# A change to a kernel

A Trainium2 kernel in raw Bass. Each change is traced through the code before it is run; then its result is given, and at the end why.

## The inputs

The reference program's inputs, by name, type and shape:

~~~text
x: float32 [128, 64, 128]
adj: float32 [64, 64]
L0_gnn_W1: float32 [128, 128]
L0_gnn_b1: float32 [128]
L0_gnn_W2: float32 [128, 128]
L0_gnn_b2: float32 [128]
L0_ffn_router_w: float32 [8, 128]
L0_ffn_w1: float32 [8, 341, 128]
L0_ffn_w2: float32 [8, 128, 341]
L0_ffn_w3: float32 [8, 341, 128]
L1_gnn_W1: float32 [256, 128]
L1_gnn_b1: float32 [256]
L1_gnn_g1: float32 [256]
L1_gnn_be1: float32 [256]
L1_gnn_W2: float32 [128, 256]
L1_gnn_b2: float32 [128]
L1_gnn_g2: float32 [128]
L1_gnn_be2: float32 [128]
L1_ffn_Wr: float32 [128, 8]
L1_ffn_W1s: float32 [128, 512]
L1_ffn_b1s: float32 [512]
L1_ffn_W2s: float32 [512, 128]
L1_ffn_b2s: float32 [128]
L1_ffn_W1p: float32 [8, 128, 512]
L1_ffn_b1p: float32 [8, 512]
L1_ffn_W2p: float32 [8, 512, 128]
L1_ffn_b2p: float32 [8, 128]
~~~

## The kernel

This version passes the check below. Parts that the changes do not touch are left out, as marked.

~~~python
import numpy as np
import concourse.bass as bass
from concourse import mybir
from contextlib import ExitStack
F32 = mybir.dt.float32
I32 = mybir.dt.int32
U32 = mybir.dt.uint32
ALU = mybir.AluOpType
ACT = mybir.ActivationFunctionType
AX = mybir.AxisListType
N = 64
P = 128
D = 128
STEPS = N - 2
HALF = N // 2
POINTS = (16, 28, 28)
MOST = max(POINTS)
PASSES = len(POINTS)
REFINE = 3
BIG = 1e15
ND, NP, NA = 12, 6, 5
LEVELS = 6
EARLY_SUMS = 108
SCALE_AT = 9
LATE_SUMS = 2 * N + 1 - EARLY_SUMS
C_ID = 0
C_ONE = C_ID + P
C_LOW = C_ONE + P
C_FLIP = C_LOW + N
C_PAIR = C_FLIP + N
C_GRID = C_PAIR + P
C_PT = C_GRID + POINTS[0]
C_DOWN = C_PT + MOST
C_J = C_DOWN + N
C_THR = C_J + 1
C_COLS = C_THR + N
def constants():
    c = np.zeros((P, C_COLS), np.float32)
    i = np.arange(P)
    c[:, C_ID:C_ID + P] = np.eye(P)
# ... lines 41 to 51 left out
    def __init__(self, eng, sem):
        self.eng, self.sem, self.n = eng, sem, 0
    def inc(self, ins):
        self.n += 1
        ins.then_inc(self.sem, 1)
        return self.n
    def chain(self, ins):
        self.eng.wait_ge(self.sem, self.inc(ins))
        return self.n
class Events:
    MADE = dict(
# ... lines 63 to 71 left out
    def __init__(self, S):
        self.sem = {name: S(f"eig_{engine}_event") for engine, names in self.MADE.items() for name in names}
        self.place = {name: i + 1 for names in self.MADE.values() for i, name in enumerate(names)}
    def on(self, name):
        return self.sem[name], 1
    def at(self, name):
        return self.sem[name], self.place[name]
def eig_memory(sb, wide):
    m = {}
    for name, shape in dict(
        A=[N, N], AT=[P, N], rowsum=[P, 4], dinv=[P, 4], dd=[P, N], L=[N, N], H=[N, N],
        Ah=[P, N], QT=[N, N], Q=[N, N], c=[N, 8], AI=[N, 2 * N],
        T=[N, N], QA=[N, N], B=[N, N], VR=[N, N], VRT=[N, N], hjunk=[N, N], SS=[N, N], VV=[N, N], YY=[N, N], F=[N, N],
        PA=[N, N], PAT=[N, N], PB=[N, N], PBT=[N, N], WA=[N, N], WB=[N, N], YTN=[N, N],
        TB=[P, N], EB=[P, N], NE2=[P, N], lim=[P, 8], xs=[P, MOST], RC=[P, MOST], cnt=[P, MOST], below=[N, P],
        JX=[P, MOST], SG=[P, 4 * MOST],
        TX1=[P, N], PV1=[P, N],
        PVC=[P, N], DM=[N, N], g=[N, N], g2=[N, N], onehot=[N, N], rf=[N, N], rb=[N, N], zf=[N, N], zb=[N, N],
        Z=[N, N], ZT=[N, N], sq=[N, N], zc=[N, 8],
        X=[N, N], XT=[N, N], R=[N, N], AX=[N, N], LD=[N, N], den=[N, N], num=[N, N], E0=[N, N], mask=[N, N], GR=[N, N], sq2=[N, N], den2=[N, N], inv=[N, N], NEB=[N, N], picks=[N, 2], chosen=[P, MOST],
        W=[N, N], sg=[N, 12], sc=[N, 24], UT2=[N, P],
    ).items():
        m[name] = sb("eg_" + name, shape)
    size = HALF * MOST
    m["picks"] = m["picks"].bitcast(U32)
# ... lines 97 to 102 left out
def at_step(k):
    trailing = N - 1 - k
    return trailing, trailing - 1
def tridiagonal_vector(nc, dve, S, E, C, m, ps):
    V, c, SS = nc.vector, m["c"], m["SS"]
    hd, hp, ha = S("hh_dve"), S("hh_pe"), S("hh_act")
    A = m["AI"][:, N:2 * N]
# ... lines 110 to 115 left out
        def done(n):
            dve.wait_ge(hd, k * ND + n)
# ... lines 118 to 150 left out
def tridiagonal_tensor(nc, pe, S, E, C, m, ps):
    T = nc.tensor
    hd, hp = S("hh_dve"), S("hh_pe")
    A = m["AI"][:, N:2 * N]
# ... lines 155 to 157 left out
        def from_column(out, rows, col, rhs):
            T.matmul(out, A[0:rows, col:col + 1].to_broadcast([rows, N]), rhs, start=True, stop=True).then_inc(hp, 1)
# ... lines 160 to 169 left out
def tridiagonal_scalar(nc, act, S, E, C, m, ps, t):
    F = nc.scalar
# ... lines 172 to 194 left out
def basis_tensor(nc, pe, S, E, C, m, ps):
    T = nc.tensor
# ... lines 197 to 233 left out
CHAIN = 2 + 4 * (HALF - 1)
def sect_at(p):
    return sum(CHAIN + (10 if n == 0 else 8 if n + 1 < PASSES else 6) for n in range(p))
def sections_vector(nc, dve, S, E, C, m, ps, t, rest):
    V = nc.vector
    TB, NE2, lim = m["TB"], m["NE2"], m["lim"]
    sect = S("sect_dve")
    for p, points in enumerate(POINTS):
        done = [sect_at(p)]
        TX, PV = m["TX"][p], m["PV"][p]
        xs, RC, JX, cnt = (m[n][:, 0:points] for n in ("xs", "RC", "JX", "cnt"))
        def link(ins):
            done[0] += 1
            ins.then_inc(sect, 1)
            dve.wait_ge(sect, done[0])
        places = C[:, C_PT:C_PT + points] if p else C[:, C_GRID:C_GRID + points]
        link(V.tensor_scalar(xs, places, lim[:, 4:5], lim[:, 3:4], ALU.mult, ALU.add))
        if p:
            dve.wait_ge(S("sect_sign"), p * HALF)
        link(V.tensor_tensor(TX, TB[:, 0:HALF].unsqueeze(2).to_broadcast([P, HALF, points]),
                             xs.unsqueeze(1).to_broadcast([P, HALF, points]), ALU.subtract))
        last = TX[:, 0, :]
        halves = (slice(0, points // 2), slice(points // 2, points))
        def step(ins):
            done[0] += 1
            ins.then_inc(sect, 1)
        for i in range(1, HALF):
# ... lines 261 to 269 left out
            if p == 1 and i == SCALE_AT:
                first_norm_scale(nc, dve, rest, S, E, t)
        dve.wait_ge(sect, done[0])
        link(V.reciprocal(RC[0:N, :], last[0:N, :]))
# ... lines 274 to 295 left out
def sections_scalar(nc, act, S, E, m, t):
    SG = m["SG"].rearrange("p (w q) -> p w q", w=4)
# ... lines 298 to 315 left out
def sections_tensor(nc, pe, S, E, C, m, ps):
    T = nc.tensor
    pair = C[:, C_PAIR:C_PAIR + P]
    SG = m["SG"].rearrange("p (w q) -> p w q", w=4)
# ... lines 320 to 334 left out
def eig_vector(nc, dve, S, E, C, m, ps, t, rest):
    UB, UTB, AHB = t["UB"], t["UTB"], t["AHB"]
    V = nc.vector
# ... lines 338 to 340 left out
    A, AT = m["A"], m["AT"]
# ... lines 342 to 386 left out
    SS, AI, F = m["SS"], m["AI"], m["F"]
# ... lines 388 to 417 left out
    ch(V.tensor_scalar(lim[:, 4:5], lim[:, 2:3], 2.0 / (N * POINTS[0] + 1), None, ALU.mult))
    sections_vector(nc, dve, S, E, C, m, ps, t, rest)
    TX, PV, RC = m["TX1"], m["PV1"], m["RC"]
    points = POINTS[-1]
# ... lines 422 to 425 left out
    a = own.inc(V.copy_predicated(m["PICK"], m["chosen"].unsqueeze(1).to_broadcast([P, HALF - 1, points]),
                                  m["PV"][-1][:, 1:HALF, :]))
    V.scalar_tensor_tensor(out=m["JX"][:, 0:points], in0=m["xs"][:, 0:points], scalar=1.0, in1=RC[:, 0:points], op0=ALU.mult,
                           op1=ALU.mult, accum_out=lim[:, 6:7]).then_inc(*E.on("lam_ready"))
    dve.wait_ge(own.sem, a)
# ... lines 431 to 440 left out
    DF, DM, NEB = m["PVC"][0:N, :], m["DM"], m["NEB"]
# ... lines 442 to 467 left out
    Z = m["Z"]
# ... lines 469 to 478 left out
    cuts, after = slice(15, 48, 16), slice(16, 49, 16)
# ... lines 480 to 569 left out
def eig_tensor(nc, pe, S, E, C, m, ps):
    T = nc.tensor
    ident, ones, flip = C[0:N, C_ID:C_ID + N], C[0:N, C_ONE:C_ONE + P], C[0:N, C_FLIP:C_FLIP + N]
    twice = C[0:N, C_PAIR:C_PAIR + P]
    def mm(out, lhsT, rhs):
        return T.matmul(out, lhsT, rhs, start=True, stop=True)
# ... lines 576 to 616 left out
    pe.wait_ge(*E.at(f"x_ready{REFINE}"))
    mm(ps[0][0:N, 0:N], m["X"][:, :], m["Q"][:, :]).then_inc(*E.on("w_ready"))
    pe.wait_ge(*E.at("ut_ready"))
    mm(ps[1][:, 0:N], m["UT2"][:, :], ident).then_inc(*E.on("blocks_ready"))
    mm(ps[2][:, 0:N], twice, m["UT2"][:, 0:N]).then_inc(*E.on("turned_blocks_ready"))
def eig_pool(nc, pool, S, m):
    pool.wait_ge(S("sect_dve"), sect_at(1))
    nc.gpsimd.memset(m["PICK"], 0.0).then_inc(S("sect_blank"), 1)
def eig_scalar(nc, act, S, E, C, m, ps, t):
    act.wait_ge(S("const_in"), 16)
    act.wait_ge(*E.at("deg_ready"))
    act.wait_ge(S("eig_dve"), 1)
    nc.scalar.activation(m["c"][:, 2:4], m["c"][:, 0:2], ACT.Sqrt).then_inc(*E.on("deg_root"))
    tridiagonal_scalar(nc, act, S, E, C, m, ps, t)
    basis_scalar(nc, act, S, E, m, ps)
    sections_scalar(nc, act, S, E, m, t)
    act.wait_ge(*E.at("znorm2"))
    nc.scalar.activation(m["zc"][:, 3:4], m["zc"][:, 2:3], ACT.Sqrt).then_inc(*E.on("znorm"))
    act.wait_ge(*E.at("turned_blocks_ready"))
    nc.scalar.copy(t["UTB"][0:N, 0:N], ps[2][0:N, 0:N]).then_inc(S("ut_half"), 1)
    nc.scalar.copy(t["UTB"][N:P, N:P], ps[2][N:P, 0:N]).then_inc(*E.on("ut_blocks"))
TILES = 16
PAIRS = 4
TOK = PAIRS * P
E8 = 8
HID0 = 341
CH0 = [(0, 128), (128, 128), (256, 85)]
CH1 = 4
EPS = 1e-5
GQ = 8
GROUPS = N // GQ
GT = GQ // PAIRS
TS = 256
TOKENS = TILES * TOK
NT = (2 * TOKENS + E8 * (TS - 1)) // TS
CAP = TOKENS + TS
ROW = P + 2
NOWHERE = 1 << 20
WB = (2 * HID0 + 3 * P, 2 * CH1 * P + CH1)
WST = (WB[0], WB[1] + P)
WSH = 2 * CH1 * P + CH1 + P
CHUNKS = (3, CH1)
BLOCKS = 10
SPLIT = (True, True)
PURE = -(-(TOKENS - E8 * (TS - 1)) // TS)
FIRSTS = (TOKENS + E8 * (TS - 1)) // TS
EARLY = 54
RING = 18
EACH = 8
ZERO = E8 * CAP * ROW // (P * BLOCKS)
K_TRI = 0
K_W8 = K_TRI + P
K_RESET = K_W8 + E8 * GQ
K_CARRY = K_RESET + 2 * E8 * GQ
K_BASE = K_CARRY + E8
K_IOTA = K_BASE + E8
K_J = K_IOTA + 32
K_J256 = K_J + 1
K_R2 = K_J256 + 1
K_OFF = K_R2 + 2
K_COLS = K_OFF + E8
def route_constants():
    c = np.zeros((P, K_COLS), np.float32)
    i = np.arange(P)
    c[:, K_TRI:K_TRI + P] = i[:, None] < i[None, :]
    c[:, K_W8:K_W8 + E8 * GQ] = np.repeat(E8 - np.arange(E8), GQ)
    c[:, K_RESET:K_RESET + 2 * E8 * GQ] = np.tile(np.arange(GQ) > 0, 2 * E8)
    c[0, K_CARRY:K_CARRY + E8] = CAP * np.arange(E8)
    c[:, K_BASE:K_BASE + E8] = CAP * np.arange(E8)
    c[:, K_IOTA:K_IOTA + 32] = TS * np.arange(32)
    c[:, K_J] = i
    c[:, K_J256] = TS * i
    c[:, K_R2] = 2 * i
    c[:, K_R2 + 1] = 2 * i + 1
    c[:, K_OFF:K_OFF + E8] = np.arange(E8)
    return c
SM = {}
def small_layout():
    at = 0
    for name, n in dict(w1g0=P, w2g0=P, b1g0=1, wr0=E8, wr1=E8, w1g1=2 * P, b1g1=2, w2g1=2 * P, b2g1=1, g1=2, be1=2,
                        g2=1, be2=1, b2row=TOK).items():
        SM[name] = (at, at + n)
        at += n
    return at
SMALL = small_layout()
def group(ap):
    return ap.rearrange("p (e q) -> p q e", e=E8)
def by_expert(ap):
    return ap.rearrange("p (e q) -> p e q", q=GQ)
def per_q(ap):
    return ap.unsqueeze(2).to_broadcast([P, GQ, E8])
ROUTED = dict(lg=TILES, lg_free=GROUPS, carried=GROUPS, rank=GROUPS, slots=2 * GROUPS, shift=GROUPS, gap=GROUPS, exp=2 * GROUPS,
              picked=GROUPS, gates=GROUPS, total=1, limits=1, limit_row=1, first=1)
SENT = [16 * N if split else 32 * N for split in SPLIT]
def due(s, lag):
    g, rest = divmod(s - lag, GT)
    return [g] if rest == 0 and 0 <= g < GROUPS else []
class Router:
    def __init__(self, nc, S, K, t, ps, layer):
        self.nc, self.S, self.K, self.t, self.layer = nc, S, K, t, layer
        self.split = SPLIT[layer]
        self.ways = 2 if self.split else 1
        self.lg, self.rank = ps[5][:, 0:E8 * GQ], ps[7][:, 0:self.ways * E8 * GQ]
        self.total, self.limit = ps[5][:, 256:256 + self.ways * E8], ps[5][:, 272:272 + NT]
    def s(self, name):
        return self.S(f"route_{name}")
    def past(self, name, n):
        return ROUTED[name] * self.layer + n
    def logits(self, pe, tile, xT):
        g = tile // GT
        if tile % GT == 0 and g >= 1:
            pe.wait_ge(self.s("lg_free"), self.past("lg_free", g))
        for q in range(PAIRS):
            at = (tile % GT) * PAIRS + q
            ins = self.nc.tensor.matmul(group(self.lg)[:, at, :], xT[:, q * P:(q + 1) * P],
                                        self.t[f"wr{self.layer}"], start=True, stop=True)
        ins.then_inc(self.s("lg"), 1)
# ... lines 734 to 767 left out
    def marks(self):
        r = self.t["rt"]
        return r["o"] if self.split else r["s"]
    def exp(self, act, g):
        s, c = self.s, self.t["rc"]
        if self.layer == 0:
            act.wait_ge(s("shift"), self.past("shift", g + 1))
            self.nc.scalar.activation(self.t["rt"]["x"], self.t["rt"]["x"], ACT.Exp).then_inc(s("exp"), 1)
        act.wait_ge(s("gap"), self.past("gap", g + 1))
        self.nc.scalar.activation(c["e2"], c["d"], ACT.Exp).then_inc(s("exp"), 1)
    def count(self, pe, g):
        T, r = self.nc.tensor, self.t["rt"]
        ones = self.t["ones"]
        pe.wait_ge(self.s("picked"), self.past("picked", g + 1))
        if g >= 1:
            pe.wait_ge(self.s("slots"), self.past("slots", 2 * g))
        T.matmul(self.rank, self.K[:, K_TRI:K_TRI + P], self.marks(), start=True, stop=False)
        T.matmul(self.rank, ones, r["e"][:, 0:self.ways * E8 * GQ], start=False, stop=True).then_inc(self.s("rank"), 1)
# ... lines 786 to 798 left out
    def gates(self, dve, own, g):
# ... lines 800 to 809 left out
        own.chain(V.reciprocal(c["m1"], c["mx"]))
        V.tensor_copy(self.t["pay"][:, qs, P + 1], c["m1"]).then_inc(own.sem, 1); own.n += 1
        own.chain(V.tensor_tensor(self.t["gate2"][:, qs], c["m1"], c["e2"], ALU.mult))
        V.nop().then_inc(s("gates"), 1)
    def scatter(self, pool, g, xs, ready):
        pool.wait_ge(self.s("slots"), self.past("slots", 2 * (g + 1)))
        pool.wait_ge(self.s("gates"), self.past("gates", g + 1))
        ready(g)
        for q in range(g * GQ, (g + 1) * GQ):
            self.send(q, 0, xs).then_inc(self.s("sent"), 16)
    def mark_second(self, pool):
        self.all_sent(pool)
        self.nc.gpsimd.iota(self.t["payi"][:, :, P], pattern=[[1, N]], base=TOKENS, channel_multiplier=N
                            ).then_inc(self.s("marked"), 1)
        self.nc.gpsimd.tensor_copy(self.t["pay"][:, :, P + 1], self.t["gate2"]).then_inc(self.s("marked"), 1)
        pool.wait_ge(self.s("marked"), 2 * (self.layer + 1))
    def send(self, q, k, xs):
        return self.nc.gpsimd.indirect_dma_start(
            out=xs, out_offset=bass.IndirectOffsetOnAxis(ap=self.t["slot"][:, k, q:q + 1], axis=0),
            in_=self.t["pay"][:, q, :], in_offset=None, bounds_check=E8 * CAP - 1, oob_is_err=False)
    def all_sent(self, eng):
        eng.wait_ge(self.s("sent"), sum(SENT[:self.layer + 1]))
    def table(self, dve, own):
        V, K, c, S, s = self.nc.vector, self.K, self.t["rc"], self.S, self.s
# ... lines 834 to 838 left out
        def by_part(ap):
            return ap.rearrange("p (k e) -> p k e", e=E8)
        def each_part(ap):
            return ap.unsqueeze(1).to_broadcast([P, parts, E8])
# ... lines 843 to 883 left out
    def real_rows(self, dve, own):
        V, K, s = self.nc.vector, self.K, self.s
        dve.wait_ge(s("limit_row"), self.past("limit_row", 1))
        for h in range(2):
            own.chain(V.tensor_scalar(self.t["real"][:, :, h], self.limit, K[:, K_R2 + h:K_R2 + h + 1],
                                      None, ALU.is_gt))
    def second_slots(self, own, ahead, base, step, look):
        V, second = self.nc.vector, self.t["second"]
        look = look.rearrange("p (q e) -> p q e", e=E8)
        own.inc(V.tensor_copy(step[:, 0:1], ahead[:, 0:1]))
        own.inc(V.tensor_tensor(step[:, 1:E8], ahead[:, 1:E8], ahead[:, 0:E8 - 1], ALU.subtract))
        own.chain(V.tensor_tensor(look, second.unsqueeze(2).to_broadcast([P, N, E8]),
                                  base.unsqueeze(1).to_broadcast([P, N, E8]), ALU.is_ge))
        own.chain(V.tensor_tensor(look, look, step.unsqueeze(1).to_broadcast([P, N, E8]), ALU.mult))
        own.chain(V.tensor_reduce(self.t["after"], look, AX.X, ALU.add))
        V.tensor_tensor(self.t["slot"][:, 1, :], second, self.t["after"], ALU.add).then_inc(self.s("second"), 1)
    def sum_counts(self, pe):
        s = self.s
        pe.wait_ge(s("carried"), self.past("carried", GROUPS))
        self.nc.tensor.matmul(self.total, self.t["ones"], self.t["carry"][:, GROUPS, :], start=True,
                              stop=True).then_inc(s("total"), 1)
    def spread_limits(self, pe):
        s = self.s
        pe.wait_ge(s("limits"), self.past("limits", 1))
        self.nc.tensor.matmul(self.limit, self.t["ones"], self.t["tb"]["diag"][:, 0:NT], start=True,
                              stop=True).then_inc(s("limit_row"), 1)
def pairs(ap):
    return ap.rearrange("p (q d) -> p q d", q=PAIRS)
def norm_sums(V, dve, own, t, x, eps_sem):
    for q in range(PAIRS):
        n = own.inc(V.bn_stats(t["bn"][:, q, :], x[:, q, :]))
    dve.wait_ge(own.sem, n)
    for q in range(PAIRS):
        n = own.inc(V.bn_aggr(t["mv"][:, q, :], t["bn"][:, q, :]))
    dve.wait_ge(own.sem, n)
    V.tensor_scalar(t["sd"][:, 0, :], t["mv"][:, :, 1], EPS, None, ALU.add).then_inc(eps_sem, 1)
# ... lines 920 to 938 left out
def first_norm_root(nc, act, S, E, t):
    A, l = nc.scalar, t["l1"]
    act.wait_ge(S("l1_sq"), N)
    A.activation(l["var"], l["sq"], ACT.Copy, scale=1.0 / D, bias=EPS).then_inc(*E.on("l1_var"))
    act.wait_ge(*E.at("l1_var"))
    A.activation(l["root"], l["var"], ACT.Sqrt).then_inc(*E.on("l1_root"))
def first_norm_scale(nc, dve, own, S, E, t):
    V, l = nc.vector, t["l1"]
    dve.wait_ge(*E.at("l1_root"))
    own.chain(V.reciprocal(l["inv"], l["root"]))
    V.tensor_tensor(l["off"], l["nm"], l["inv"], ALU.mult).then_inc(*E.on("l1_scale"))
def first_norm_apply(nc, act, S, E, t, q):
    l = t["l1"]
    if q == 0:
        act.wait_ge(*E.at("l1_scale"))
    nc.scalar.activation(t["mixed"][:, q, 0:P], t["X"][:, q, :], ACT.Identity, bias=l["off"][:, q:q + 1],
                         scale=l["inv"][:, q:q + 1]).then_inc(S("l1_done"), 1)
A0_STEPS = TILES + 5
def gnn0_pe(nc, pe, S, E, t, ps, route):
    T = nc.tensor
    for s in range(A0_STEPS):
        if s < TILES:
# ... lines 961 to 968 left out
            for q in range(PAIRS):
                ins = T.matmul(ps[0][:, q * P:(q + 1) * P], t["mixed"][:, s * PAIRS + q, 0:P], t["UB"], start=True, stop=True)
            ins.then_inc(S("a0_agg"), 1)
        for g in due(s, GT + 4):
            route.count(pe, g)
# ... lines 974 to 981 left out
        if 3 <= s < TILES + 3:
# ... lines 983 to 985 left out
            for q in range(PAIRS):
                ins = T.transpose(ps[4][:, q * P:(q + 1) * P], t["pay"][:, (s - 3) * PAIRS + q, 0:P], t["ident"])
            ins.then_inc(S("a0_t"), 1)
        if s < TILES:
# ... lines 990 to 1001 left out
def gnn0_act(nc, act, S, t, ps, route):
    A = nc.scalar
    act.wait_ge(S("small_in"), 16)
    for s in range(A0_STEPS):
# ... lines 1006 to 1008 left out
        if s < TILES:
            act.wait_ge(S("a0_agg"), s + 1)
            if s >= 2:
                act.wait_ge(S("a0_h"), s - 1)
# ... lines 1013 to 1023 left out
        if s < TILES:
            act.wait_ge(S("a0_h"), s + 1)
            if s >= 2:
                act.wait_ge(S("a0_o"), s - 1)
            A.activation(t["gh"][s % 2], ps[1][:, :], ACT.Relu, bias=t["b1g0"]).then_inc(S("a0_gh"), 1)
        for g in due(s, GT + 3):
            route.exp(act, g)
def gnn0_dve(nc, dve, own, S, t, ps, route):
    V, X = nc.vector, t["X"]
    dve.wait_ge(S("a0_rows"), 1)
    V.tensor_copy(t["rows"], ps[6][:, 0:1]).then_inc(S("a0_rows_out"), 1)
    dve.wait_ge(S("cleared"), 16 * BLOCKS)
    for s in range(A0_STEPS):
        if 2 <= s < TILES + 2:
            T = s - 2
            dve.wait_ge(S("a0_root"), T + 1)
            own.chain(V.reciprocal(t["sd"][:, 2, :], t["sd"][:, 1, :]))
            for q in range(PAIRS):
                ins = V.tensor_scalar(t["pay"][:, T * PAIRS + q, 0:P], X[:, T * PAIRS + q, :], t["mv"][:, q, 0:1],
                                      t["sd"][:, 2, q:q + 1], ALU.subtract, ALU.mult)
            ins.then_inc(S("a0_xh2"), 1)
        for g in due(s, GT + 3):
            route.choose(dve, own, g)
        for g in due(s, GT + 4):
            route.place(dve, own, g)
            route.gates(dve, own, g)
        if 1 <= s <= TILES:
            T = s - 1
            xt = X[:, T * PAIRS:(T + 1) * PAIRS, :]
            dve.wait_ge(S("a0_out"), s)
            dve.wait_ge(S("a0_pre"), s)
            if T >= 1:
                dve.wait_ge(S("a0_xh2"), T)
            V.tensor_tensor(xt, xt, pairs(ps[3][:, :]), ALU.add).then_inc(S("a0_xadd"), 1)
            dve.wait_ge(S("a0_xadd"), T + 1)
            norm_sums(V, dve, own, t, xt, S("a0_var"))
def clear_rows(nc, pool, S, zeros, xs):
    nc.gpsimd.memset(zeros, 0.0).then_inc(S("zeros"), 1)
    pool.wait_ge(S("zeros"), 1)
    pool.wait_ge(S("x_in"), 32)
    blocks = xs.rearrange("r c -> (r c)").rearrange("(n p x) -> n p x", p=P, x=ZERO)
    for n in range(BLOCKS):
        pool.dma_start(blocks[n], zeros).then_inc(S("cleared"), 16)
    pool.wait_ge(S("cleared"), 16 * BLOCKS)
def mark_first(nc, pool, S, t, layer):
    nc.gpsimd.iota(t["payi"][:, :, P], pattern=[[1, N]], base=0, channel_multiplier=N).then_inc(S("ids"), 1)
    pool.wait_ge(S("ids"), layer + 1)
def gnn0_pool(nc, pool, S, t, route, xs):
    mark_first(nc, pool, S, t, 0)
    pool.wait_ge(S("a0_rows_out"), 1)
    pool.wait_ge(S("small_in"), 16)
    nc.gpsimd.tensor_scalar(t["b2mixed"], t["b2row"], t["rows"], None, ALU.mult).then_inc(S("a0_b2"), 1)
    pool.wait_ge(S("a0_b2"), 1)
    pool.wait_ge(S("l1_done"), N)
    for T in range(TILES):
        xt = t["X"][:, T * PAIRS:(T + 1) * PAIRS, :]
        nc.gpsimd.tensor_tensor(xt, xt, pairs(t["b2mixed"]), ALU.add).then_inc(S("a0_pre"), 1)
    def ready(g):
        pool.wait_ge(S("a0_xh2"), GT * (g + 1))
    for g in range(GROUPS):
        route.scatter(pool, g, xs, ready)
def uses(slot, ways):
    return len(range(slot, NT, ways))
FIRST_LAYER = dict(w=NT, t=NT, xt=NT, goal=NT, ys=NT, freed=NT - 3, up=3 * NT, hs=3 * NT, hh=3 * NT,
                   down=3 * NT)
FIRST_LAYER.update({f"xin{i}": 16 * uses(i, 4) for i in range(4)})
FIRST_LAYER.update({f"back{i}": 32 * uses(i, 3) for i in range(3)})
def experts_sp(nc, sp, S, t, route, xs, planes):
    layer = route.layer
    s = lambda n: S(f"tile_{n}")
    past = lambda name, n: FIRST_LAYER[name] * layer + n
    route.all_sent(sp)
    sp.wait_ge(S("route_first"), layer + 1)
    for j in range(NT):
        if route.split and j == PURE:
            sp.wait_ge(S("route_sent_second"), 16 * N * sum(SPLIT[:layer + 1]))
        at = sp.value_load(t["first"][j:j + 1, 0:1], min_val=0, max_val=E8 * CAP - TS)
        if j >= 4:
            sp.wait_ge(s("t"), past("t", j - 3))
            sp.wait_ge(s("goal"), past("goal", j - 3))
            sp.wait_ge(s("ys"), past("ys", j - 3))
        sp.dma_start(t["xin"][j % 4], xs[bass.ds(at, TS), :].rearrange("(p h) c -> p (h c)", h=2)
                     ).then_inc(s(f"xin{j % 4}"), 16)
        if EARLY <= j < EARLY + TILES:
            fetch_early(sp, S, t, planes, layer, j - EARLY)
def experts_pool(nc, pool, S, t, route, xs, planes):
    layer = route.layer
    s = lambda n: S(f"tile_{n}")
    past = lambda name, n: FIRST_LAYER[name] * layer + n
    def give_back(j):
        pool.wait_ge(s("goal"), past("goal", j + 1))
        if j >= 3:
            pool.wait_ge(s(f"back{j % 3}"), past(f"back{j % 3}", 32 * (j // 3)))
            pool.nop().then_inc(s("freed"), 1)
        pool.wait_ge(s("ys"), past("ys", j + 1))
        for h in range(2):
            nc.gpsimd.indirect_dma_start(
                out=planes, out_offset=bass.IndirectOffsetOnAxis(ap=t["goal"][:, j * 2 + h:j * 2 + h + 1], axis=0),
                in_=t["ysb"][j % RING][:, h, :], in_offset=None, bounds_check=2 * TOKENS - 1, oob_is_err=False,
            ).then_inc(s(f"back{j % 3}"), 16)
    j = 0
    if route.split:
        pool.wait_ge(S("route_second"), sum(SPLIT[:layer + 1]))
        route.mark_second(pool)
        for q in range(N):
            route.send(q, 1, xs).then_inc(S("route_sent_second"), 16)
            if q % EACH == EACH - 1:
                give_back(j)
                j += 1
    for j in range(j, NT):
        give_back(j)
def experts_dve(nc, dve, own, S, t, ps, route):
# ... lines 1136 to 1138 left out
    V, W = nc.vector, t["W"]
    def weights(j):
        expert = dve.value_load(t["expert"][j:j + 1, 0:1], min_val=0, max_val=E8 - 1)
        if j >= 2:
            dve.wait_ge(s("down"), past("down", CHUNKS[layer] * (j - 1)))
        if layer == 1:
            if j >= 2:
                dve.wait_ge(s("biased"), j - 1)
            V.tensor_copy(t["wst"][j % 2][:, WB[1]:WST[1]], t["b2p"][:, bass.ds(expert * P, P)]).then_inc(s("b2"), 1)
        V.tensor_copy(t["wst"][j % 2][:, 0:WB[layer]], W[:, bass.ds(expert * WB[layer], WB[layer])]).then_inc(s("w"), 1)
    def turned(j):
        dve.wait_ge(s(f"xin{j % 4}"), past(f"xin{j % 4}", 16 * (j // 4 + 1)))
        V.copy_predicated(t["goal"][:, 2 * j:2 * j + 2], t["real"][:, j, :],
                          t["xini"][j % 4].rearrange("p (h c) -> p h c", h=2)[:, :, P]).then_inc(s("goal"), 1)
        dve.wait_ge(s("t"), past("t", j + 1))
        if j >= 2:
            dve.wait_ge(s("down"), past("down", CHUNKS[layer] * (j - 1)))
        V.tensor_copy(t["xte"][j % 2], ps[6][:, 0:TS]).then_inc(s("xt"), 1)
# ... lines 1157 to 1198 left out
def experts_act(nc, act, S, t, ps, layer):
    s = lambda n: S(f"tile_{n}")
    past = lambda name, n: FIRST_LAYER[name] * layer + n
    A = nc.scalar
    n_c = CHUNKS[layer]
    for j in range(NT):
        for c in range(n_c):
            n = n_c * j + c
            act.wait_ge(s("up"), past("up", n + 1))
            if layer == 0:
                w = CH0[c][1]
                if j >= 1:
                    act.wait_ge(s("hh"), past("hh", n - 2))
                A.activation(t["hs"][c][0:w, :], ps[c][0:w, 0:TS], ACT.Silu).then_inc(s("hs"), 1)
            else:
                if j >= 1:
                    act.wait_ge(s("down"), past("down", n - 3))
                A.activation(t["hh"][c], ps[c][:, 0:TS], ACT.Gelu,
                             bias=t["wst"][j % 2][:, 2 * CH1 * P + c:2 * CH1 * P + c + 1]).then_inc(s("hh"), 1)
def experts_pe(nc, pe, S, t, ps, layer):
    s = lambda n: S(f"tile_{n}")
    past = lambda name, n: FIRST_LAYER[name] * layer + n
    T = nc.tensor
    n_c = CHUNKS[layer]
    def turn_in(j):
        pe.wait_ge(s(f"xin{j % 4}"), past(f"xin{j % 4}", 16 * (j // 4 + 1)))
        if j >= 1:
            pe.wait_ge(s("xt"), past("xt", j))
        for h in range(2):
            ins = T.transpose(ps[6][:, h * P:(h + 1) * P], t["xin"][j % 4][:, h * ROW:h * ROW + P], t["ident"])
        ins.then_inc(s("t"), 1)
    def up(j, c):
# ... lines 1231 to 1242 left out
    def down(j, c):
        n = CH0[c][1] if layer == 0 else P
        at = 2 * HID0 if layer == 0 else CH1 * P
        pe.wait_ge(s("hh"), past("hh", n_c * j + c + 1))
        if c == 0 and j >= 2:
            pe.wait_ge(s("ys"), past("ys", j - 1))
        for h in range(2):
            ins = T.matmul(ps[4 + j % 2][:, h * P:(h + 1) * P], t["hh"][c][0:n, h * P:(h + 1) * P],
                           t["wst"][j % 2][0:n, at + c * P:at + (c + 1) * P], start=(c == 0 and h == 0),
                           stop=(c == n_c - 1 and h == 1))
        ins.then_inc(s("down"), 1)
# ... lines 1254 to 1264 left out
def plane(planes, k, T):
    return planes.rearrange("(k p q) c -> k p q c", k=2, p=P)[k][:, T * PAIRS:(T + 1) * PAIRS, :]
def fetch_early(sp, S, t, planes, layer, T):
    if T == 0:
        sp.wait_ge(S("tile_freed"), FIRST_LAYER["freed"] * layer + FIRSTS)
    if T >= 4:
        sp.wait_ge(S("early_add"), TILES * layer + T - 3)
    sp.dma_start(t["yb"][T], plane(planes, 0, T)).then_inc(S(f"early{T % 4}"), 16)
def fetch_second(sp, S, t, planes, layer):
    sp.wait_ge(S("early_add"), TILES * (layer + 1))
    for w in range(3):
        sp.wait_ge(S(f"tile_back{w}"), 32 * uses(w, 3) * (layer + 1))
    for T in range(TILES):
        if T >= 8:
            sp.wait_ge(S("late_add"), TILES * layer + T - 7)
        sp.dma_start(t["yb"][T], plane(planes, 1, T)).then_inc(S(f"late{T % 8}"), 16)
def add_plane(V, dve, S, t, layer, T, name, lanes):
    xt = t["X"][:, T * PAIRS:(T + 1) * PAIRS, :]
    dve.wait_ge(S(f"{name}{T % lanes}"), 16 * (TILES // lanes * layer + T // lanes + 1))
    V.tensor_tensor(xt, xt, t["yb"][T], ALU.add).then_inc(S(f"{name}_add"), 1)
MIX_STEPS = TILES + 4
def mix_dve(nc, dve, own, S, t):
    V = nc.vector
    for s in range(MIX_STEPS):
# ... lines 1289 to 1291 left out
        if s >= 4:
            T = s - 4
# ... lines 1294 to 1305 left out
def mix_act(nc, act, S, t, ps):
    A = nc.scalar
    for s in range(MIX_STEPS):
# ... lines 1309 to 1311 left out
        if 2 <= s <= TILES + 1:
            T = s - 2
# ... lines 1314 to 1317 left out
        if 1 <= s <= TILES:
            T = s - 1
# ... lines 1320 to 1327 left out
        if 3 <= s <= TILES + 2:
            T = s - 3
# ... lines 1330 to 1333 left out
def mix_pe(nc, pe, S, t, ps):
    T = nc.tensor
# ... lines 1336 to 1351 left out
def batch_norm_dve(nc, dve, own, S, t, n, chunks, stats, gamma, beta, out):
    V = nc.vector
    dve.wait_ge(S(f"bn{n}_stats"), chunks * TILES)
    for c in range(chunks):
        own.chain(V.bn_aggr(t["bmv"][:, c, :], stats[:, c, :]))
    V.tensor_scalar(t["bsd"][:, 0:chunks], t["bmv"][:, 0:chunks, 1], EPS, None, ALU.add).then_inc(S(f"bn{n}_var"), 1)
    dve.wait_ge(S(f"bn{n}_root"), 1)
    own.chain(V.reciprocal(t["bsd"][:, 4:4 + chunks], t["bsd"][:, 2:2 + chunks]))
    own.chain(V.tensor_tensor(out[:, 0, :], t["bsd"][:, 4:4 + chunks], gamma, ALU.mult))
    own.chain(V.tensor_tensor(t["bsd"][:, 6:6 + chunks], t["bmv"][:, 0:chunks, 0], out[:, 0, :], ALU.mult))
    V.tensor_tensor(out[:, 1, :], beta, t["bsd"][:, 6:6 + chunks], ALU.subtract).then_inc(S(f"bn{n}_ready"), 1)
def batch_norm_act(nc, act, S, t, n, chunks):
    act.wait_ge(S(f"bn{n}_var"), 1)
    nc.scalar.activation(t["bsd"][:, 2:2 + chunks], t["bsd"][:, 0:chunks], ACT.Sqrt).then_inc(S(f"bn{n}_root"), 1)
def out_act(nc, act, S, t):
    act.wait_ge(S("bn1_ready"), 1)
    for T in range(TILES):
        if T >= 3:
            act.wait_ge(S("o_mm"), T - 2)
        for c in range(2):
            ins = nc.scalar.activation(t["hid"][T % 3][:, c, :], t["HP"][:, c, T * TOK:(T + 1) * TOK], ACT.Relu,
                                       bias=t["bn1"][:, 1, c:c + 1], scale=t["bn1"][:, 0, c:c + 1])
        ins.then_inc(S("o_hid"), 1)
def out_pe(nc, pe, S, t, ps):
    for T in range(TILES):
        pe.wait_ge(S("o_hid"), T + 1)
        if T >= 3:
            pe.wait_ge(S("o_out"), T - 2)
        for c in range(2):
            ins = nc.tensor.matmul(ps[T % 3][:, :], t["w2g1"][:, c * P:(c + 1) * P], t["hid"][T % 3][:, c, :],
                                   start=(c == 0), stop=(c == 1))
        ins.then_inc(S("o_mm"), 1)
def out_dve(nc, dve, S, t, ps):
    V = nc.vector
    for T in range(TILES):
        tk = slice(T * TOK, (T + 1) * TOK)
        dve.wait_ge(S("o_mm"), T + 1)
        V.tensor_scalar(t["OUT1"][:, tk], ps[T % 3][:, :], t["b2g1"], None, ALU.add).then_inc(S("o_out"), 1)
        dve.wait_ge(S("o_out"), T + 1)
        V.bn_stats(t["bno"][:, 0, T * 6:(T + 1) * 6], t["OUT1"][:, tk]).then_inc(S("bn2_stats"), 1)
A1_STEPS = TILES + 7
LAG = 6
RATE = 6
UNITS = 2 * CH1 * TILES
A1_STEPS = 3 + -(-UNITS // RATE)
PLACED = TILES + 3
def units(s):
    return range(max(0, RATE * (s - 3)), min(UNITS, max(0, RATE * (s - 2))))
def unit(n):
    i, k = divmod(n, 2 * CH1)
    return i, k, k in (0, 1, 3, 5), (0, 1, 0, 2, 1, 3, 2, 3)[k]
def gnn1_pe(nc, pe, S, t, ps, route):
    T = nc.tensor
    def up(i, c):
        n = CH1 * i + c
        if c == 0:
            pe.wait_ge(S("a1_xT"), i + 1)
        if n >= 2:
            pe.wait_ge(S("a1_hh"), n - 1)
        T.matmul(ps[2 + c % 2][:, :], t["WS"][:, c * P:(c + 1) * P], t["x1"][i], start=True,
                 stop=True).then_inc(S("a1_up"), 1)
    def down(i, c):
        pe.wait_ge(S("a1_hh"), CH1 * i + c + 1)
        if c == 0 and i >= 2:
            pe.wait_ge(S("a1_xsh"), i - 1)
        for q in range(PAIRS):
            ins = T.matmul(ps[4 + 2 * (i % 2)][:, q * P:(q + 1) * P], t["sh"][c][:, q * P:(q + 1) * P],
                           t["WS"][:, (CH1 + c) * P:(CH1 + c + 1) * P], start=(c == 0 and q == 0),
                           stop=(c == CH1 - 1 and q == PAIRS - 1))
        ins.then_inc(S("a1_down"), 1)
    def shared(n):
        i, k, rising, c = unit(n)
        if rising:
            up(i, c)
        else:
            down(i, c)
    pe.wait_ge(S("w1_in"), 32)
    for s in range(A1_STEPS):
# ... lines 1430 to 1445 left out
        if 2 <= s < TILES + 2:
# ... lines 1447 to 1450 left out
            for q in range(PAIRS):
                ins = T.transpose(ps[1][:, q * P:(q + 1) * P], t["pay"][:, i * PAIRS + q, 0:P], t["ident"])
            ins.then_inc(S("a1_t2"), 1)
        for n in todo[2:4]:
# ... lines 1455 to 1460 left out
def gnn1_act(nc, act, S, t, ps, route):
    A = nc.scalar
    def gelu(n):
        i, k, rising, c = unit(n)
        if not rising:
            return
        n = CH1 * i + c
        act.wait_ge(S("a1_up"), n + 1)
        if n >= CH1:
            act.wait_ge(S("a1_down"), n - CH1 + 1)
        A.activation(t["sh"][c], ps[2 + c % 2][:, :], ACT.Gelu,
                     bias=t["WS"][:, 2 * CH1 * P + c:2 * CH1 * P + c + 1]).then_inc(S("a1_hh"), 1)
# ... lines 1473 to 1489 left out
def gnn1_dve(nc, dve, own, S, t, ps, route):
    V, X = nc.vector, t["X"]
    def affine(T):
        if T >= 2:
            dve.wait_ge(S("a1_t1"), T - 1)
        V.tensor_scalar(t["mgm"][T % 2], t["OUT1"][:, T * TOK:(T + 1) * TOK], t["bn2"][:, 0, 0:1], t["bn2"][:, 1, 0:1],
                        ALU.mult, ALU.add).then_inc(S("a1_gm"), 1)
    def add_shared(i):
        xt = X[:, i * PAIRS:(i + 1) * PAIRS, :]
        dve.wait_ge(S("a1_xh"), i + 1)
        dve.wait_ge(S("a1_down"), CH1 * (i + 1))
        V.tensor_tensor(xt, xt, pairs(ps[4 + 2 * (i % 2)][:, :]), ALU.add).then_inc(S("a1_xsh"), 1)
    dve.wait_ge(S("bn2_ready"), 1)
    affine(0)
    for s in range(A1_STEPS):
        if s + 1 < TILES:
            affine(s + 1)
        if 1 <= s <= TILES:
            T = s - 1
            dve.wait_ge(S("a1_root"), s)
            own.chain(V.reciprocal(t["sd"][:, 2, :], t["sd"][:, 1, :]))
            for q in range(PAIRS):
                ins = V.tensor_scalar(t["pay"][:, T * PAIRS + q, 0:P], X[:, T * PAIRS + q, :], t["mv"][:, q, 0:1],
                                      t["sd"][:, 2, q:q + 1], ALU.subtract, ALU.mult)
            ins.then_inc(S("a1_xh"), 1)
# ... lines 1515 to 1542 left out
    for n in units(A1_STEPS - 1):
        i, k, rising, c = unit(n)
        if k == 2 * CH1 - 1:
            add_shared(i)
def gnn1_pool(nc, pool, S, t, route, xs):
    pool.wait_ge(S("bn2_ready"), 1)
    mark_first(nc, pool, S, t, 1)
    def ready(g):
        pool.wait_ge(S("a1_xh"), GT * (g + 1))
    for g in range(GROUPS):
        route.scatter(pool, g, xs, ready)
def last_dve(nc, dve, S, t):
    V = nc.vector
    for T in range(TILES):
        dve.wait_ge(S("early_add"), TILES + T + 1)
        add_plane(V, dve, S, t, 1, T, "late", 8)
def last_store(pool, S, t, out):
    for T in range(TILES):
        qs = slice(T * PAIRS, (T + 1) * PAIRS)
        pool.wait_ge(S("late_add"), TILES + T + 1)
        pool.dma_start(out[:, qs, :], t["X"][:, qs, :]).then_inc(S("stored"), 16)
    pool.wait_ge(S("stored"), 16 * TILES)
def build(nc, d, out, scratch):
    with ExitStack() as ctx:
        def sb(name, shape):
            return ctx.enter_context(nc.sbuf_tensor(name, shape, F32))
        sems = {}
        def S(name):
            if name not in sems:
                sems[name] = ctx.enter_context(nc.semaphore(name))
            return sems[name]
        xs, planes = scratch
        ps = [ctx.enter_context(nc.psum_tensor(f"bank{i}", [P, 512], F32)) for i in range(8)]
        C = sb("consts", [P, C_COLS])
        K = sb("kroute", [P, K_COLS])
        small = sb("small", [P, SMALL])
        X = sb("X", [P, N, D])
        U1 = sb("u1", [P, TOKENS])
        PAY = sb("pay", [P, 2 * N * ROW])
        W = sb("wreg", [P, E8 * WB[1] + WSH])
        assert E8 * WB[0] <= E8 * WB[1] + WSH
        work = sb("work", [P, 10 * TOK])
        t = dict(X=X, W=W, ident=C[:, C_ID:C_ID + P], ones=C[:, C_ONE:C_ONE + P])
        for name, (a, b) in SM.items():
            t[name] = small[:, a:b]
        for name in ("UB", "UTB", "AHB"):
            t[name] = sb(name, [P, P])[:, :]
        t["pay"], t["mixed"] = [PAY[:, k * N * ROW:(k + 1) * N * ROW].rearrange("p (q r) -> p q r", r=ROW) for k in range(2)]
        t["payi"] = PAY[:, :].bitcast(I32)[:, 0:N * ROW].rearrange("p (q r) -> p q r", r=ROW)
        t["HP"] = PAY[:, 0:2 * TOKENS].rearrange("p (c t) -> p c t", c=2)
        t["OUT1"] = U1[:, :]
        t["yb"] = [pairs(U1[:, T * TOK:(T + 1) * TOK]) for T in range(TILES)]
        t["WS"] = W[:, E8 * WB[1]:E8 * WB[1] + WSH]
        r = sb("rt", [P, 11 * E8 * GQ])
        t["rt"] = {n: r[:, k * E8 * GQ:(k + 1) * E8 * GQ] for k, n in enumerate(("a", "b", "x", "s", "lg", "o1", "o2"))}
        t["rt"].update({n: r[:, k * E8 * GQ:(k + 2) * E8 * GQ] for n, k in (("o", 5), ("i", 7), ("e", 9))})
        r = sb("rc", [P, 6 * GQ])
        t["rc"] = {n: r[:, k * GQ:(k + 1) * GQ] for k, n in enumerate(("m1", "m2", "mx", "d", "e2", "z"))}
        ways = [2 if split else 1 for split in SPLIT]
        carry = sb("carry", [P, sum(ways) * (GROUPS + 1) * E8])
        slot = ctx.enter_context(nc.sbuf_tensor("slot", [P, 2, 2, N], I32))
        ints = ctx.enter_context(nc.sbuf_tensor("ints", [P, 2, 2], I32))
        goal = ctx.enter_context(nc.sbuf_tensor("goal", [P, 2, 2 * NT], I32))
        real = ctx.enter_context(nc.sbuf_tensor("real", [P, 2, 2 * NT], U32))
        r = sb("tb", [P, 8 * 3 * E8 + P + 1])
        t["tb"] = {n: r[:, k * 3 * E8:(k + 1) * 3 * E8] for k, n in enumerate(("n", "k", "end", "start", "u", "m", "e", "f"))}
        t["tb"]["diag"] = r[:, 24 * E8:24 * E8 + P]
        t["tb"]["v"] = r[:, 24 * E8 + P:24 * E8 + P + 1]
        t["bn"], t["mv"], t["sd"] = sb("bn", [P, PAIRS, 6]), sb("mv", [P, PAIRS, 2]), sb("sd", [P, 3, PAIRS])
        nm = sb("norm", [P, 2, 2, PAIRS])
        t["norm"] = [nm[:, w, :, :] for w in range(2)]
        t["bnh"], t["bno"] = sb("bnh", [P, 2, TILES * 6]), sb("bno", [P, 1, TILES * 6])
        t["bmv"], t["bsd"], t["bn1"], t["bn2"] = sb("bmv", [P, 2, 2]), sb("bsd", [P, 8]), sb("bn1", [P, 2, 2]), sb("bn2", [P, 2, 1])
        at = [0]
        def room(region, n):
            at[0] += n
            return region[:, at[0] - n:at[0]]
        def take(n):
            return room(work, n)
        at[0] = N * ROW
        t["wst"] = [room(PAY, WST[1]) for _ in range(2)]
        xin = [room(PAY, 2 * ROW) for _ in range(4)]
        t["xin"], t["xini"] = xin, [a.bitcast(I32) for a in xin]
        for name, n in dict(xte=2, hh=4, hs=3).items():
            t[name] = [room(PAY, TS) for _ in range(n)]
        t["ysb"] = [work[:, k * TS:(k + 1) * TS].rearrange("p (h c) -> p h c", h=2) for k in range(RING)]
        t["yt"] = [room(PAY, TS).rearrange("p (h c) -> p h c", h=2) for _ in range(2)]
        t["b2p"] = room(PAY, E8 * P)
        at[0] = 0
        t["mxh"] = [pairs(take(TOK)) for _ in range(2)]
# ... lines 1633 to 1648 left out
        def piece(name, shape):
            w = shape[1]
            spot[0] += w
            return U1[0:shape[0], spot[0] - w:spot[0]]
        m = eig_memory(piece, work)
        assert spot[0] <= 13 * TOK, spot
        def layer_view(layer):
            v = dict(t)
            lo, w = sum(ways[:layer]), ways[layer]
            v["carry"] = carry[:, lo * (GROUPS + 1) * E8:(lo + w) * (GROUPS + 1) * E8].rearrange("p (g e) -> p g e", e=w * E8)
            v["slot"] = slot[:, layer, :, :]
            v["first"], v["expert"] = ints[:, layer, 0:1], ints[:, layer, 1:2]
            v["goal"] = goal[:, layer, :]
            v["real"] = real[:, layer, :].rearrange("p (j h) -> p j h", h=2)
            return v
        views = [layer_view(0), layer_view(1)]
        routes = [Router(nc, S, K, views[k], ps, k) for k in range(2)]
        E = Events(S)
        block = ctx.enter_context(nc.Block())
        @block.sync
        def _(sp):
            sp.dma_start(C[:, :], d["consts"]).then_inc(S("const_in"), 16)
            sp.dma_start(m["A"], d["adj"]).then_inc(S("adj_in"), 16)
            sp.dma_start(m["AT"][0:N, :], d["adjT"]).then_inc(S("adj_in"), 16)
            sp.dma_start(m["AT"][N:P, :], d["adjT"]).then_inc(S("adj_in"), 16)
            for h in range(2):
                sp.dma_start(X[h * N:(h + 1) * N, :, :],
                             d["x"].rearrange("(p two) n d -> two n p d", two=2)[h]).then_inc(S("x_in"), 16)
            sp.dma_start(small[:, :], d["small"]).then_inc(S("small_in"), 16)
            sp.dma_start(K[:, :], d["kroute"]).then_inc(S("kroute_in"), 16)
            sp.dma_start(W[:, 0:E8 * WB[0]], d["w0"]).then_inc(S("w0_in"), 16)
            experts_sp(nc, sp, S, views[0], routes[0], xs, planes[0])
            fetch_second(sp, S, t, planes[0], 0)
            sp.wait_ge(S("tile_w"), NT)
            sp.dma_start(W[:, 0:E8 * WB[1]], d["w1"]).then_inc(S("w1_in"), 16)
            sp.dma_start(t["WS"], d["ws"]).then_inc(S("w1_in"), 16)
            sp.wait_ge(S("o_hid"), TILES)
            sp.dma_start(t["b2p"], d["b2p"]).then_inc(S("b2p_in"), 16)
            experts_sp(nc, sp, S, views[1], routes[1], xs, planes[1])
            fetch_second(sp, S, t, planes[1], 1)
        @block.tensor
        def _(pe):
            eig_tensor(nc, pe, S, E, C, m, ps)
            pe.wait_ge(S("kroute_in"), 16)
            gnn0_pe(nc, pe, S, E, t, ps, routes[0])
            routes[0].sum_counts(pe)
            routes[0].spread_limits(pe)
            experts_pe(nc, pe, S, views[0], ps, 0)
            mix_pe(nc, pe, S, t, ps)
            out_pe(nc, pe, S, t, ps)
            gnn1_pe(nc, pe, S, t, ps, routes[1])
            experts_pe(nc, pe, S, views[1], ps, 1)
        @block.vector
        def _(dve):
            own = Count(dve, S("dve_own"))
            eig_vector(nc, dve, S, E, C, m, ps, t, own)
            dve.wait_ge(S("small_in"), 16)
            dve.wait_ge(S("kroute_in"), 16)
            for layer in range(2):
                w = 2 if SPLIT[layer] else 1
                own.chain(nc.vector.tensor_copy(views[layer]["carry"][:, 0, :].rearrange("p (k e) -> p k e", e=E8),
                                                K[:, K_CARRY:K_CARRY + E8].unsqueeze(1).to_broadcast([P, w, E8])))
            gnn0_dve(nc, dve, own, S, t, ps, routes[0])
            routes[0].table(dve, own)
            routes[0].real_rows(dve, own)
            experts_dve(nc, dve, own, S, views[0], ps, routes[0])
            mix_dve(nc, dve, own, S, t)
            batch_norm_dve(nc, dve, own, S, t, 1, 2, t["bnh"], t["g1"], t["be1"], t["bn1"])
            out_dve(nc, dve, S, t, ps)
            batch_norm_dve(nc, dve, own, S, t, 2, 1, t["bno"], t["g2"], t["be2"], t["bn2"])
            gnn1_dve(nc, dve, own, S, t, ps, routes[1])
            experts_dve(nc, dve, own, S, views[1], ps, routes[1])
            last_dve(nc, dve, S, t)
        @block.scalar
        def _(act):
            eig_scalar(nc, act, S, E, C, m, ps, t)
            gnn0_act(nc, act, S, t, ps, routes[0])
            experts_act(nc, act, S, views[0], ps, 0)
            mix_act(nc, act, S, t, ps)
            batch_norm_act(nc, act, S, t, 1, 2)
            out_act(nc, act, S, t)
            batch_norm_act(nc, act, S, t, 2, 1)
            gnn1_act(nc, act, S, t, ps, routes[1])
            experts_act(nc, act, S, views[1], ps, 1)
        @block.gpsimd
        def _(pool):
            clear_rows(nc, pool, S, PAY[:, 0:ZERO], xs)
            eig_pool(nc, pool, S, m)
            gnn0_pool(nc, pool, S, t, routes[0], xs)
            experts_pool(nc, pool, S, views[0], routes[0], xs, planes[0])
            pool.wait_ge(S("early_add"), TILES)
            for T in range(TILES):
                add_plane(nc.gpsimd, pool, S, t, 0, T, "late", 8)
            gnn1_pool(nc, pool, S, t, routes[1], xs)
            experts_pool(nc, pool, S, views[1], routes[1], xs, planes[1])
            last_store(pool, S, t, out)
def kernel(x, adj, L0_gnn_W1, L0_gnn_b1, L0_gnn_W2, L0_gnn_b2, L0_ffn_router_w, L0_ffn_w1, L0_ffn_w2, L0_ffn_w3,
           L1_gnn_W1, L1_gnn_b1, L1_gnn_g1, L1_gnn_be1, L1_gnn_W2, L1_gnn_b2, L1_gnn_g2, L1_gnn_be2,
           L1_ffn_Wr, L1_ffn_W1s, L1_ffn_b1s, L1_ffn_W2s, L1_ffn_b2s, L1_ffn_W1p, L1_ffn_b1p, L1_ffn_W2p, L1_ffn_b2p):
    import concourse.bacc as bacc
    from concourse.bass_utils import run_bass_kernel_spmd
    A = np.asarray
    def column(a, n=1):
        return A(a).reshape(n, P).T
    def rows(a):
        a = A(a)
        return a.reshape(-1, P, a.shape[-1]).transpose(1, 0, 2).reshape(P, -1)
    small = dict(
        w1g0=A(L0_gnn_W1), w2g0=A(L0_gnn_W2), b1g0=column(L0_gnn_b1), wr0=A(L0_ffn_router_w).T, wr1=A(L1_ffn_Wr),
        w1g1=A(L1_gnn_W1).T, b1g1=column(L1_gnn_b1, 2), w2g1=rows(A(L1_gnn_W2).T), b2g1=column(L1_gnn_b2),
        g1=column(L1_gnn_g1, 2), be1=column(L1_gnn_be1, 2), g2=column(L1_gnn_g2), be2=column(L1_gnn_be2),
        b2row=np.tile(A(L0_gnn_b2).reshape(1, P), (P, PAIRS)),
    )
    w0 = np.zeros((P, E8, WB[0]), np.float32)
    w0[:, :, 0:HID0] = A(L0_ffn_w1).transpose(2, 0, 1)
    w0[:, :, HID0:2 * HID0] = A(L0_ffn_w3).transpose(2, 0, 1)
    for c, (a, w) in enumerate(CH0):
        w0[0:w, :, 2 * HID0 + c * P:2 * HID0 + (c + 1) * P] = A(L0_ffn_w2)[:, :, a:a + w].transpose(2, 0, 1)
    w1 = np.zeros((P, E8, WB[1]), np.float32)
    w1[:, :, 0:CH1 * P] = A(L1_ffn_W1p).transpose(1, 0, 2)
    w1[:, :, CH1 * P:2 * CH1 * P] = A(L1_ffn_W2p).reshape(E8, CH1, P, P).transpose(2, 0, 1, 3).reshape(P, E8, CH1 * P)
    w1[:, :, 2 * CH1 * P:2 * CH1 * P + CH1] = A(L1_ffn_b1p).reshape(E8, CH1, P).transpose(2, 0, 1)
    ws = np.concatenate([A(L1_ffn_W1s), rows(L1_ffn_W2s), column(L1_ffn_b1s, CH1),
# ... lines 1772 to 1779 left out
    d = {k[3:]: nc.dram_tensor(k, v.shape, F32, kind="ExternalInput").ap() for k, v in arrays.items()}
    out = nc.dram_tensor("out", (N, P, D), F32, kind="ExternalOutput").ap()
    xs = nc.dram_tensor("rows", (E8 * CAP, ROW), F32).ap()
    planes = [nc.dram_tensor(f"planes{n}", (2 * TOKENS, D), F32).ap() for n in range(2)]
    build(nc, d, out.rearrange("q r d -> r q d"), (xs, planes))
    r = run_bass_kernel_spmd(nc, [arrays], core_ids=[0])
    return r.results[0]["out"].reshape(2 * N, N, D)
~~~

## The check

Each version is built for the chip and then run in the instruction-level simulator with its race detector on. The run must end, and the outputs must be finite and agree with the reference within bounds. A version can fail by a data race, a semaphore race, a deadlock, NaN or inf, wrong values, a read of memory that it has not written, or a refusal by the build. The simulator fills memory that was never written with NaN and refuses most reads of bytes that still belong to an earlier tile.

## Change 1, to the kernel above

~~~diff
--- before.py
+++ after.py
@@ -650,13 +650,13 @@
 TOKENS = TILES * TOK
 NT = (2 * TOKENS + E8 * (TS - 1)) // TS
 CAP = TOKENS + TS
-ROW = P + 2
+ROW = P + 16
 NOWHERE = 1 << 20
 WB = (2 * HID0 + 3 * P, 2 * CH1 * P + CH1)
 WST = (WB[0], WB[1] + P)
 WSH = 2 * CH1 * P + CH1 + P
 CHUNKS = (3, CH1)
-BLOCKS = 10
+BLOCKS = 11
 SPLIT = (True, True)
 PURE = -(-(TOKENS - E8 * (TS - 1)) // TS)
 FIRSTS = (TOKENS + E8 * (TS - 1)) // TS
@@ -664,6 +664,7 @@
 RING = 18
 EACH = 8
 ZERO = E8 * CAP * ROW // (P * BLOCKS)
+PAY_COLS = 16640
 K_TRI = 0
 K_W8 = K_TRI + P
 K_RESET = K_W8 + E8 * GQ
@@ -1057,9 +1058,10 @@
             V.tensor_tensor(xt, xt, pairs(ps[3][:, :]), ALU.add).then_inc(S("a0_xadd"), 1)
             dve.wait_ge(S("a0_xadd"), T + 1)
             norm_sums(V, dve, own, t, xt, S("a0_var"))
-def clear_rows(nc, pool, S, zeros, xs):
+def clear_rows(nc, pool, S, zeros, rest, xs):
     nc.gpsimd.memset(zeros, 0.0).then_inc(S("zeros"), 1)
-    pool.wait_ge(S("zeros"), 1)
+    nc.gpsimd.memset(rest, 0.0).then_inc(S("zeros"), 1)
+    pool.wait_ge(S("zeros"), 2)
     pool.wait_ge(S("x_in"), 32)
     blocks = xs.rearrange("r c -> (r c)").rearrange("(n p x) -> n p x", p=P, x=ZERO)
     for n in range(BLOCKS):
@@ -1069,7 +1071,6 @@
     nc.gpsimd.iota(t["payi"][:, :, P], pattern=[[1, N]], base=0, channel_multiplier=N).then_inc(S("ids"), 1)
     pool.wait_ge(S("ids"), layer + 1)
 def gnn0_pool(nc, pool, S, t, route, xs):
-    mark_first(nc, pool, S, t, 0)
     pool.wait_ge(S("a0_rows_out"), 1)
     pool.wait_ge(S("small_in"), 16)
     nc.gpsimd.tensor_scalar(t["b2mixed"], t["b2row"], t["rows"], None, ALU.mult).then_inc(S("a0_b2"), 1)
@@ -1078,6 +1079,8 @@
     for T in range(TILES):
         xt = t["X"][:, T * PAIRS:(T + 1) * PAIRS, :]
         nc.gpsimd.tensor_tensor(xt, xt, pairs(t["b2mixed"]), ALU.add).then_inc(S("a0_pre"), 1)
+    pool.wait_ge(S("a0_agg"), 2)
+    mark_first(nc, pool, S, t, 0)
     def ready(g):
         pool.wait_ge(S("a0_xh2"), GT * (g + 1))
     for g in range(GROUPS):
@@ -1578,7 +1581,7 @@
         small = sb("small", [P, SMALL])
         X = sb("X", [P, N, D])
         U1 = sb("u1", [P, TOKENS])
-        PAY = sb("pay", [P, 2 * N * ROW])
+        PAY = sb("pay", [P, PAY_COLS])
         W = sb("wreg", [P, E8 * WB[1] + WSH])
         assert E8 * WB[0] <= E8 * WB[1] + WSH
         work = sb("work", [P, 10 * TOK])
@@ -1587,7 +1590,8 @@
             t[name] = small[:, a:b]
         for name in ("UB", "UTB", "AHB"):
             t[name] = sb(name, [P, P])[:, :]
-        t["pay"], t["mixed"] = [PAY[:, k * N * ROW:(k + 1) * N * ROW].rearrange("p (q r) -> p q r", r=ROW) for k in range(2)]
+        t["pay"] = PAY[:, 0:N * ROW].rearrange("p (q r) -> p q r", r=ROW)
+        t["mixed"] = PAY[:, PAY_COLS - N * P:PAY_COLS].rearrange("p (q r) -> p q r", r=P)
         t["payi"] = PAY[:, :].bitcast(I32)[:, 0:N * ROW].rearrange("p (q r) -> p q r", r=ROW)
         t["HP"] = PAY[:, 0:2 * TOKENS].rearrange("p (c t) -> p c t", c=2)
         t["OUT1"] = U1[:, :]
@@ -1732,7 +1736,7 @@
             experts_act(nc, act, S, views[1], ps, 1)
         @block.gpsimd
         def _(pool):
-            clear_rows(nc, pool, S, PAY[:, 0:ZERO], xs)
+            clear_rows(nc, pool, S, PAY[:, 0:ZERO], PAY[:, ZERO:PAY_COLS - N * P], xs)
             eig_pool(nc, pool, S, m)
             gnn0_pool(nc, pool, S, t, routes[0], xs)
             experts_pool(nc, pool, S, views[0], routes[0], xs, planes[0])
~~~

### Trace

1. The hunks in order.
- `ROW` 130 → 144: the row stride of `pay`, `payi`, `xin`, `xs`, and `ZERO`.
- `BLOCKS` 10 → 11: `ZERO`, the count on `cleared`.
- `PAY_COLS = 16640`: new width of `PAY`.
- `clear_rows`: a second memset over `rest`; the wait on `zeros` becomes 2.
- `gnn0_pool`: `mark_first` leaves the top of the function.
- `gnn0_pool`: `mark_first` returns after the `a0_pre` loop, behind `pool.wait_ge(S("a0_agg"), 2)`.
- `PAY` is allocated with `PAY_COLS`.
- `pay` is columns 0 to `N * ROW`; `mixed` is the last `N * P` columns, stride 128.
- The call passes `PAY[:, ZERO:PAY_COLS - N * P]` as `rest`.

2. Sizes. `TOKENS` = 8192, `CAP` = 8448, `E8 * CAP` = 67584 rows. `xs` holds 67584 × 144 = 9,732,096 elements. `ZERO` = 9,732,096 / (128 × 11) = 6912 exactly, so the rearrange gives 11 blocks. Before: 67584 × 130 / 1280 = 6864, also exact. `cleared` is waited at `16 * BLOCKS` = 176 in both `clear_rows` and `gnn0_dve`. `PAY` was 2 × 64 × 130 = 16640 columns and stays 16640; SBUF use is unchanged.

3. Rooms inside `PAY`. `at[0]` starts at 9216. `WST[1]` = 1028 + 128 = 1156, twice 2312; `xin` 4 × 288 = 1152; `xte`, `hh`, `hs` 9 × 256 = 2304; `yt` 512; `b2p` 1024. The sum is 7304, ending at 16520, inside 16640. `HP` covers 0 to 16384 as before. These fit.

4. The new overlap. `pay` spans 0 to 9216; `mixed` spans 8448 to 16640. Columns 8448 to 9216 are shared: `mixed` rows 0 to 5 (768 / 128 = 6). In `pay`, row 58 starts at 8352, so its columns 96 to 143 lie at 8448 to 8495; rows 59 to 63 start at 8496, 8640, 8784, 8928, 9072. `mixed` rows 0 to 3 are read by the `a0_agg` matmuls of step 0, rows 4 and 5 by those of step 1. Each writer and reader of `pay` rows 58 to 63 is taken in turn.

5. The iota. `mark_first` writes `payi[:, :, P]` at 144q + 128: for q = 57 that is 8336, outside `mixed`; for q = 58 to 63 it is 8480, 8624, 8768, 8912, 9056, 9200, which are `mixed` rows 0, 1, 2, 3, 4, 5. Can it overwrite them before they are read? `ins.then_inc(S("a0_agg"), 1)` sits on the last matmul of each step, and the Trainium skill (TensorE: Matmul & The Clock Gate) states that matmuls start and end in program order. So `a0_agg` ≥ 2 means rows 0 to 7 have been read. The ScalarE writes of `mixed` are behind `pool.wait_ge(S("l1_done"), N)`. The iota is ordered after both.

6. Does the new wait block for ever? `a0_agg` = 2 comes at TensorE steps 0 and 1. The first thing that depends on `ids` is `scatter`, whose semaphore `sent` is waited for only by `all_sent` after this phase. All sixteen `a0_pre` increments are issued before the new wait, so `gnn0_dve` is not starved. The TensorE waits of those steps (lines 961 to 968) are left out. No cycle shows in the printed lines.

7. The iota beside VectorE's writes. The iota now runs while `gnn0_dve` writes `pay[:, q, 0:P]` and `gates` writes column `P + 1`; these are other elements than column `P`. The reader is `send`, behind `pool.wait_ge(S("ids"), layer + 1)`, which stands before the scatter loop. The transposes read `0:P` only. This closes.

8. VectorE's writes into the overlap. Rows 58 and 59 belong to T = 14, rows 60 to 63 to T = 15, written at s = 16 and 17. At s = T + 1 VectorE has passed `dve.wait_ge(S("a0_out"), s)`, with s = 15 and 16. `a0_out` follows the chain `a0_agg`, `a0_h`, `a0_gh` on TensorE and ScalarE; `act.wait_ge(S("a0_agg"), s + 1)` is printed, the increments of `a0_out` are left out. `gates` for group 7 (rows 56 to 63) runs at s = 6 + 14 = 20, later still. Nothing printed lets these writes precede step 1's matmuls.

9. The new memset. `rest` is columns 6912 to 8448, disjoint from `zeros` and from `mixed`, so the two neighbouring GpSimd memsets share no byte, and `first_norm_apply` touches none of `rest`. `wait_ge(S("zeros"), 2)` needs both increments. Later writers are ordered: the DMAs start after that wait, VectorE waits `cleared` ≥ 176, and the iota follows the same wait on the GpSimd queue. GpSimd may memset SBUF.

10. Pad columns in layer 0. `send` now reads all 144 columns of `pay[:, q, :]`, and no routing step writes 130 to 143. Who writes them? For rows 0 to 47 (below 6912) the first memset; for rows 48 to 57 (last pad at 8351) the second. Row 58's pad lies at 8482 to 8495 and row 63's at 9202 to 9215, inside `mixed`, written by `first_norm_apply`, which fills `0:P`, now the whole row. The order from that write to the send runs through `l1_done` on the GpSimd queue. The matmul reads of those bytes are reads only. All pads hold finite values.

11. Pad columns in layer 1. `HP` covers 0 to 16384 and rewrites these bytes in the mix phase (writer left out), read by `out_act`. `gnn1_pool` begins with `pool.wait_ge(S("bn2_ready"), 1)`, downstream of `o_hid`, `o_mm`, `o_out` and `bn2_stats` for all tiles, so the writes of `HP` precede the sends. The pads carry finite activations into `xs`.

12. Consumers of the wider row. `xin` is 2 × 144 columns; the load's `"(p h) c -> p (h c)"` gives 288. `turn_in` reads `h * ROW:h * ROW + P`; `turned` rearranges with `h=2` and reads column `P`. Both scale with `ROW`. The reader of the gate column is in lines 1157 to 1198, left out. Unsent rows of `xs` are zero from step 2's full clear. No printed compute instruction reads the pads.

13. The moved rooms against `pay`. `wst` starts at 9216, the end of `pay`, so `mark_second` and the second sends do not meet it. Every room still lies in the range of `mixed`, whose last reads are the step-15 matmuls; `experts_sp` loads `xin` only after `all_sent`, which follows group 7's gates. `b2p`, now 15496 to 16520, still overlaps `HP` and keeps `sp.wait_ge(S("o_hid"), TILES)`.

14. The removed block carried only the wait on `ids`, which moved with it; the instructions now ahead of it touch `b2mixed` and `X`, not `payi`.

15. Weighing. No printed line yields a fault. The riskiest new access is the iota into `mixed` rows 0 to 5, closed by `pool.wait_ge(S("a0_agg"), 2)` together with the `l1_done` wait. Next comes the read of the pad columns, closed by the `rest` memset and the writes of `mixed`. The remaining doubt lies in left-out lines and in how the race detector treats the strided iota beside VectorE's writes. The version is expected to pass.

Verdict before the run: it passes the check (chance of passing: 80 in 100).

### Result

The version passed the check. It also gave the right result on a Trainium2 chip.

## Why change 1 passed

A near version read memory that it had not written, or went out of bounds:

~~~text
RuntimeError: Attempt to read data for sbuf tensor pay (id: 11) accessed memory that's partially uninitialized
~~~

From that version to this one:

~~~diff
--- before.py
+++ after.py
@@ -1059,7 +1059,8 @@
             dve.wait_ge(S("a0_xadd"), T + 1)
             norm_sums(V, dve, own, t, xt, S("a0_var"))
-def clear_rows(nc, pool, S, zeros, xs):
+def clear_rows(nc, pool, S, zeros, rest, xs):
     nc.gpsimd.memset(zeros, 0.0).then_inc(S("zeros"), 1)
-    pool.wait_ge(S("zeros"), 1)
+    nc.gpsimd.memset(rest, 0.0).then_inc(S("zeros"), 1)
+    pool.wait_ge(S("zeros"), 2)
     pool.wait_ge(S("x_in"), 32)
     blocks = xs.rearrange("r c -> (r c)").rearrange("(n p x) -> n p x", p=P, x=ZERO)
@@ -1736,5 +1737,5 @@
         @block.gpsimd
         def _(pool):
-            clear_rows(nc, pool, S, PAY[:, 0:ZERO], xs)
+            clear_rows(nc, pool, S, PAY[:, 0:ZERO], PAY[:, ZERO:PAY_COLS - N * P], xs)
             eig_pool(nc, pool, S, m)
             gnn0_pool(nc, pool, S, t, routes[0], xs)
~~~

`send` copies a whole row, `in_=self.t["pay"][:, q, :]`. With `ROW = P + 2` every column had a writer: `0:P` the VectorE `tensor_scalar`, `P` the iota, `P + 1` `gates`. With `ROW = P + 16`, columns 130 to 143 have no such writer.

The memset of `zeros` ends at `ZERO` = 6912 = 48 × 144 and covers rows 0 to 47. `mixed` starts at 8448, so `first_norm_apply` fills the pads of rows 58 to 63. The pads of rows 48 to 57, 140 columns per partition, are written before the layer-0 sends only by `nc.gpsimd.memset(rest, 0.0)` over `PAY[:, ZERO:PAY_COLS - N * P]`, and `pool.wait_ge(S("zeros"), 2)` orders it before the sends.

The near version lacks that memset and stopped on `pay` being "partially uninitialized". The message names no instruction; the reader is likely `send` for q = 48, in group 6. The rule comes from the message: a DMA's read of `pay`, as in `send`, is refused if some of the bytes it covers were never written, even where nothing uses those bytes. No printed compute instruction reads the pads of `xin`, so harm on a chip is unlikely for the near version (not run).

The other risk, from the code, is the iota writing into `mixed` rows 0 to 5; `pool.wait_ge(S("a0_agg"), 2)` holds it until rows 0 to 7 are read.

The trace in hindsight. One sentence of step 12 holds for layer 0 only: `clear_rows` runs once, so in layer 1 an unsent row of `xs` is zero only if layer 0 did not send it either, and otherwise keeps layer 0's row; this did not bear on the result. Step 10 decided it: it asked who writes columns 130 to 143 and split the rows into 0 to 47, 48 to 57 and 58 to 63, which recounts correctly. Step 5 closed the iota's overlap with `mixed`. Step 15 ranked the pad read second; it is the fault the near version's run shows.

Four steps rested on left-out lines: 6 (TensorE waits of steps 0 and 1), 8 (increments of `a0_out`), 11 (writer of `HP`) and 12 (reader of the gate column). The pass settles for the simulator that the `a0_agg` wait does not deadlock and that the race detector accepts the strided iota beside VectorE's writes.

To carry over. When a row is widened with padding and a DMA copies whole rows out of SBUF, list row by row which instruction writes the pad columns before the first copy, and compare the end of any existing memset with the new extent of the buffer.
